# A change to a kernel

A Trainium2 kernel in raw Bass. Each change is traced through the code before it is run; then its result is given, and at the end why.

## The inputs

The reference program's inputs, by name, type and shape:

~~~text
x: float32 [128, 64, 512]
itok_B_1_198: int32 [128]
L0_cond_weights: float32 [200, 64, 64]
L0_ffn_W1: float32 [2048, 512]
L0_ffn_b1: float32 [2048]
L0_ffn_W2: float32 [512, 2048]
L0_ffn_b2: float32 [512]
~~~

## The kernel

This version passes the check below. Parts that the changes do not touch are left out, as marked.

~~~python
import concourse.bass as bass
from concourse import mybir
from concourse.alu_op_type import AluOpType as ALU
from contextlib import ExitStack
FP32 = mybir.dt.float32
FP16 = mybir.dt.float16
I32 = mybir.dt.int32
I16 = mybir.dt.int16
ACT = mybir.ActivationFunctionType
AX = mybir.AxisListType
RMAX = bass.bass_isa.ReduceOp.max
RADD = bass.bass_isa.ReduceOp.add
P = 128
def build(nc, x, cond, wcond, W1, b1, W2, b2, out):
    HALVES, _, C, _, T = x.shape
    B = cond.shape[0]
    S = wcond.shape[0]
    H = W2.shape[1] * P
    ROWS = B * C
    R = 512
    NB = ROWS // R
    RT = R // P
    KT = T // P
    HT = H // P
    WCH = 4
    HC = HT // WCH
    LOADS = 8
    THRESHOLD, QMAX, EPS = 0.05, 7.0, 1e-8
    TOP = float(2 ** 14)
    TINY = float(2.0 ** -100)
    TINY0 = float(2.0 ** -55)
    EXPONENT = 0x7F800000
    MAGIC = 1.5 * 2 ** 23
    HB = 4
    BB = R // C
    HALF = BB // 2
    DIRECT = 2
# ... lines 38 to 42 left out
    with ctx:
        def sb(name, shape, dt):
            return ctx.enter_context(nc.sbuf_tensor(name, shape, dt))
        def pb(name, shape, dt):
            return ctx.enter_context(nc.psum_tensor(name, shape, dt))
        def sem(name):
            return ctx.enter_context(nc.semaphore(name))
        NY = NB - 2
# ... lines 51 to 55 left out
        T2T = wts[:, KT * H:2 * KT * H].rearrange("p (j n) -> p j n", j=HT)
        hsp = wts[:, 2 * KT * H:].rearrange("p (a j r) -> p a j r", a=2, j=HT)
# ... lines 58 to 70 left out
        ALL = slice(0, 2)
        CUT = {0: [(slice(m, m + 1), slice(n, n + 1)) for m in (0, 1) for n in (0, 1)],
# ... lines 73 to 75 left out
        PIECES = [(b, m, n) for b in range(NB) for m, n in CUT.get(b, [(ALL, ALL)])]
        LAST_OF = {b: i for i, (b, _, _) in enumerate(PIECES)}
        BY_VECTOR = (0, 1, 3)
        def y_of(b):
            return y[:, b, :, :] if b < NY else (yx[:, :, :], psEnd[1])[b - NY]
        def y_piece(b, m, n):
            return (y_of(b) if b < NY else psEnd[b - NY]).rearrange("p (m n) t -> p m n t", m=2)[:, m, n, :]
        def q_piece(b, m, n):
            return y_piece(b, m, n).bitcast(I16).rearrange("p m n (t w) -> p m n t w", w=2)[:, :, :, :, 0]
        def x_piece(b, m, n):
            return xhalf[b][m.start] if b in xhalf else xtail[b][:, m, n, :]
        xd = yx[:, :, :]
        csp = yc[:, :, :].bitcast(FP16).rearrange("p r t -> p (r t)")\
            .rearrange("p (a k r) -> p a k r", a=2, k=KT)
        def f16(ap):
            return ap.bitcast(FP16).rearrange("p s r t -> p (s r t)")
        def flat(ap):
            return ap.rearrange("p s r t -> p (s r t)")
        w1s, w1abs, w2s = flat(y[:, 0:4, :, :]), flat(y[:, 4:8, :, :]), flat(y[:, 8:12, :, :])
        mask1, neg2, dump2 = f16(y[:, 12:14, :, :]), f16(y[:, 6:8, :, :]), f16(y[:, 0:4, :, :])
        t1_flat, t2_flat = wts[:, 0:KT * H], wts[:, KT * H:2 * KT * H]
        QUARTER = KT * H // WCH
# ... lines 98 to 103 left out
        cf1 = y[:, 4, :, :]
        dump_x = hsp[:, 0, 0:RT, :].rearrange("p j r -> p (j r)")
        def place(ap):
            return ap.rearrange("p (m n t) -> p m n t", m=2, n=2)
        t1_rows = t1_flat.bitcast(FP32).rearrange("p (w m n t) -> p w m n t", w=2, m=2, n=2)
# ... lines 109 to 119 left out
        APART = (7, 9, 10, 11, 12)
        XS = len(xtail)
# ... lines 122 to 124 left out
        def stat(n=1):
            s = [next(slots) for _ in range(n)]
            return st[:, s[0]:s[0] + n]
# ... lines 128 to 131 left out
        dl1, nd1, dl2, nd2 = stat(), stat(), stat(), stat()
# ... lines 133 to 136 left out
        xw, xwr, bxw, pxw, rxw, sxw = (stat(2) for _ in range(6))
# ... lines 138 to 146 left out
        psH = ps[:, 0:HB, :]
        psC = ps[:, HB:HB + 2, :].rearrange("p i (k r) -> p (i k) r", k=KT // 2)
        psY = ps[:, HB + 2:, :]
        psC0 = psY[:, :, :].rearrange("p i (k r) -> p (i k) r", k=KT // 2)
        psN1, psN2 = psH[:, HB - 1, :], ps[:, HB, 0:1]
        psY0 = [psY[:, 0, :], psY[:, 1, :], psH[:, 2, :], psH[:, 3, :]]
        def half_rows(half):
            return slice(half * HALF * C, (half + 1) * HALF * C)
        psEnd = [ps[:, 0:HB, :], ps[:, HB:, :]]
        cond_loaded, b1_loaded, b2_loaded = sem("cond_loaded"), sem("b1_loaded"), sem("b2_loaded")
        w1_loaded = [sem(f"w1_loaded{c}") for c in range(LOADS)]
        w2_loaded = [sem(f"w2_loaded{c}") for c in range(WCH)]
        w_gathered = [sem("w_gathered0"), sem("w_gathered1")]
        pool_waited = sem("pool_waited")
        consts_made, idx_made, ids_made = sem("consts_made"), sem("idx_made"), sem("ids_made")
        zero_made = sem("zero_made")
        diagonal_cleared, w_spread = sem("diagonal_cleared"), sem("w_spread")
        max1_part, max1_all = sem("max1_part"), sem("max1_all")
        xwb_part, xwb_all = sem("xwb_part"), sem("xwb_all")
        x0_summed = sem("x0_summed")
        mask1_made = sem("mask1_made")
        wd_gathered = [sem(f"wd_gathered{b}") for b in range(DIRECT)]
        c0_hi_made, c0_split = sem("c0_hi_made"), sem("c0_split")
        w1abs_made = sem("w1abs_made")
        relu_summed, relu2_summed = sem("relu_summed"), sem("relu2_summed")
        max2_part, max2_all = sem("max2_part"), sem("max2_all")
        sum1_part, sum1_all = sem("sum1_part"), sem("sum1_all")
        sum2_part, sum2_all = sem("sum2_part"), sem("sum2_all")
        delta1_ready, delta2_ready = sem("delta1_ready"), sem("delta2_ready")
        t1_made, t2_made = sem("t1_made"), sem("t2_made")
        n1_counted, n2_counted = sem("n1_counted"), sem("n2_counted")
        n_read, n2_read = sem("n_read"), sem("n2_read")
        xd_loaded, xdirect_loaded = sem("xd_loaded"), [sem(f"xdirect_loaded{b}") for b in range(DIRECT)]
        xw_part, xw_all, xscale_ready = sem("xw_part"), sem("xw_all"), sem("xscale_ready")
        xhi_made, x_split = sem("xhi_made"), sem("x_split")
        c_made, c_copied = sem("c_made"), sem("c_copied")
        cmax_part, cmax_all = sem("cmax_part"), sem("cmax_all")
        cscale_ready, hscale_ready = sem("cscale_ready"), sem("hscale_ready")
        chi_made, c_split = sem("chi_made"), sem("c_split")
        h_summed, g_made, hhi_made, h_split = sem("h_summed"), sem("g_made"), sem("hhi_made"), sem("h_split")
        quarters_used = sem("quarters_used")
        y_moved = sem("y_moved")
        y_summed, y_stored, y_maxed = sem("y_summed"), sem("y_stored"), sem("y_maxed")
        dve_step = sem("dve_step")
        ymax_part, ymax_all, q_ready = sem("ymax_part"), sem("ymax_all"), sem("q_ready")
        xt_loaded = [sem(f"xt_loaded{b}") for b in range(NB)]
        xt_half_loaded = {b: [sem(f"xt_half_loaded{b}_{m}") for m in (0, 1)] for b in xhalf}
        eighth_used = sem("eighth_used")
        q_rounded_vector, q_rounded, o_made = sem("q_rounded_vector"), sem("q_rounded"), sem("o_made")
# ... lines 196 to 198 left out
        def _(sp):
            def load_direct(b):
                sp.dma_start(xdirect[b].rearrange("p (m n) t -> p m n t", m=2), x_v[:, 2 * b:2 * b + 2, :, :]).then_inc(xdirect_loaded[b], 16)
            def load_half(n, half_block):
                for a in range(2):
                    sp.dma_start(xd[a * C:(a + 1) * C, :, :].rearrange("p (s n) t -> p s (n t)", s=2),
                                 x_cgs[:, bass.ds(half_block, 1), :, :].rearrange("c g s t -> c (g s) t"))\
                        .then_inc(xd_loaded, 16)
            def load_weight(to, source, pieces, loaded):
                size = KT * H // pieces
                for c in range(pieces):
                    part = slice(c * size, (c + 1) * size)
                    sp.dma_start(to[:, part], source[:, part]).then_inc(loaded[c], 16)
            load_weight(w1s, W1.rearrange("p c k h -> p (c k h)"), LOADS, w1_loaded)
            load_direct(0)
# ... lines 214 to 219 left out
            def transfers(b, m, n):
                cut = [slice(i, i + 1) for i in range(m.start, m.stop)] if b in APART else [m]
                return [(slice(2 * b + c.start, 2 * b + c.stop), x_piece(b, c, n), n) for c in cut]
            def rows_of(view, halves, n):
                return view[:, halves, n, :]
            def load_tail(b):
                for rows, to, n in transfers(b, ALL, ALL):
                    sp.dma_start(to, rows_of(x_v, rows, n)).then_inc(xt_loaded[b], 16)
            def load_half_tail(b, h):
                m = slice(h, h + 1)
                sp.dma_start(x_piece(b, m, ALL), rows_of(x_v, slice(2 * b + h, 2 * b + h + 1), ALL))\
                    .then_inc(xt_half_loaded[b][h], 16)
            sp.wait_ge(c_made, 2 * NB)
            for b in range(2):
                load_tail(b)
            sp.wait_ge(h_summed, NB * HT - HT // 2)
            load_tail(2)
            sp.wait_ge(h_summed, NB * HT)
            for b in range(3, 5):
                load_tail(b)
            sp.wait_ge(y_moved, 1)
            sp.wait_ge(y_maxed, (NB - 1) * RT)
            load_tail(5)
            sp.wait_ge(h_split, NB * HT)
            load_tail(6)
            sp.wait_ge(quarters_used, 1)
# ... lines 246 to 253 left out
            load_half_tail(11, 1)
            sp.wait_ge(y_summed, NB * RT)
            load_half_tail(12, 0)
            load_half_tail(12, 1)
# ... lines 258 to 267 left out
        def _(pool):
            def gather(b, columns):
                nc.gpsimd.tensor_copy(ids[:, :], columns).then_inc(ids_made, 1)
                pool.wait_ge(ids_made, b - DIRECT + 1)
                pool.sem_inc(pool_waited, 1)
                for j in range(BB):
                    nc.gpsimd.indirect_dma_start(
                        out=wg[:, j, :], out_offset=None, in_=w_rows[:, :],
                        in_offset=bass.IndirectOffsetOnAxis(ap=ids[:, j:j + 1], axis=0)).then_inc(w_gathered[j // HALF], 16)
            def gather_direct(b, tiles):
                for r in tiles:
                    nc.gpsimd.indirect_dma_start(
                        out=wg[:, b * RT + r, :], out_offset=None, in_=w_rows[:, :],
                        in_offset=bass.IndirectOffsetOnAxis(ap=idsd[:, b, r:r + 1], axis=0)).then_inc(wd_gathered[b], 16)
            pool.wait_ge(idx_made, 1)
            gather_direct(0, range(RT))
            gather_direct(1, range(0, 2))
            def all_max(part, count, out_ap, in_ap, all_sem):
                pool.wait_ge(part, count)
                pool.sem_inc(pool_waited, 1)
                nc.gpsimd.partition_all_reduce(out_ap, in_ap, P, RMAX).then_inc(all_sem, 1)
            def all_max_c(b):
                all_max(cmax_part, b, mr, ms, cmax_all)
            all_max(max1_part, 1, m1r, m1, max1_all)
            gather_direct(1, range(2, RT))
            pool.wait_ge(x0_summed, 1)
            all_max(xwb_part, 1, xwbr, xwb, xwb_all)
            pool.wait_ge(sum1_part, 1)
            nc.gpsimd.partition_all_reduce(rs1r, rs1s, P, RADD).then_inc(sum1_all, 1)
            pool.wait_ge(w_spread, DIRECT)
            gather(DIRECT, idx[:, DIRECT * BB:(DIRECT + 1) * BB])
            all_max(max2_part, 1, mx2r, mx2, max2_all)
            all_max_c(1)
            pool.wait_ge(sum2_part, 1)
            nc.gpsimd.partition_all_reduce(sum2r, sum2, P, RADD).then_inc(sum2_all, 1)
            all_max(xw_part, 1, xwr, xw, xw_all)
            all_max(xw_part, 2, xwr, xw, xw_all)
            def block_step(i, columns):
                all_max_c(i + 1)
                gather(i + 2, columns)
                for h in range(2):
                    all_max(xw_part, 2 * i + 1 + h, xwr, xw, xw_all)
            with pool.Fori(1, NB - 2) as i:
                pool.wait_ge(x_split, 2 * i)
                block_step(i, idx[:, bass.ds((i + 2) * BB, BB)])
            all_max_c(NB - 1)
            pool.wait_ge(ymax_part, 1)
            nc.gpsimd.partition_all_reduce(ymr, ym, P, RMAX).then_inc(ymax_all, 1)
        @block.tensor
        def _(pe):
            def condition(b, half):
                pe.wait_ge(x_split, 2 * (b - DIRECT) + half + 1)
                pe.wait_ge(c_copied, 2 * (b - 1) + half)
                for k in range(KT):
                    tk = slice(k * P, (k + 1) * P)
                    for j in range(HALF):
                        n = half * HALF + j
                        at = half * HALF + j % 2 * 2 + j // 2
                        for a in range(2):
                            last = nc.tensor.matmul(psC[:, k, j * C:(j + 1) * C], xs[:, at, tk], ws[:, a, n, :],
                                                    start=(a == 0), stop=(a == 1))
                last.then_inc(c_made, 1)
            def condition_direct(b, half, bank):
                for k in range(KT):
                    for j in range(RT // 2):
                        r = half * RT // 2 + j
                        last = nc.tensor.matmul(bank[:, k, j * P:(j + 1) * P], xdirect[b][:, r, k * P:(k + 1) * P],
                                                wdirect[:, r, :], start=True, stop=True)
                last.then_inc(c_made, 1)
            def first(b, j, wait_bank=True, wait_c=True):
                if wait_bank:
                    pe.wait_ge(g_made, HT * b + j - HB + 1)
                for k in range(KT):
                    if wait_c and j == 0 and k % (KT // 2) == 0:
                        pe.wait_ge(c_split, 2 * (b - 1) + k // (KT // 2) + 1)
                    for a in range(2):
                        last = nc.tensor.matmul(psH[:, j % HB, :], T1T[:, j // HC, k, j % HC * P:(j % HC + 1) * P],
                                                csp[:, a, k, :], start=(k == 0 and a == 0), stop=(k == KT - 1 and a == 1))
                last.then_inc(h_summed, 1)
            def second(b, r):
                pe.wait_ge(y_stored, RT * b + r - 1)
                for j in range(HT):
                    if r == 0:
                        pe.wait_ge(h_split, HT * b + j + 1)
                    for a in range(2):
                        last = nc.tensor.matmul(psY[:, r % 2, :], hsp[:, a, j, r * P:(r + 1) * P], T2T[:, j, :],
                                                start=(j == 0 and a == 0), stop=(j == HT - 1 and a == 1))
                last.then_inc(y_summed, 1)
            def quarter(ap, c, n):
                return ap[:, c * QUARTER + n * T:c * QUARTER + (n + 1) * T]
            def count1(c):
                pe.wait_ge(mask1_made, c + 1)
                for n in range(WCH):
                    last = nc.tensor.matmul(psN1, twos[:, :], quarter(mask1, c, n), start=(c == 0 and n == 0),
                                            stop=(c == WCH - 1 and n == WCH - 1))
                if c == WCH - 1:
                    last.then_inc(n1_counted, 1)
            def count2(c):
                for n in range(QUARTER // P):
                    at = c * QUARTER + n * P
                    last = nc.tensor.matmul(psN2, neg2[:, at:at + P], twos[:, 0:1], start=(c == 0 and n == 0),
                                            stop=(c == WCH - 1 and n == QUARTER // P - 1))
                if c == WCH - 1:
                    last.then_inc(n2_counted, 1)
            pe.wait_ge(consts_made, 1)
            pe.wait_ge(xdirect_loaded[0], 16)
            pe.wait_ge(w_spread, 1)
            condition_direct(0, 0, psC)
            condition_direct(0, 1, psC0)
            for c in range(WCH):
                count1(c)
            pe.wait_ge(c0_split, 2)
            for j in range(HT):
                pe.wait_ge(t1_made, j // HC + 1)
                if j == HB - 1:
                    pe.wait_ge(n_read, 1)
                first(0, j, wait_bank=j >= HB, wait_c=False)
                if j == 0:
                    pe.wait_ge(xdirect_loaded[1], 16)
                    pe.wait_ge(w_spread, 2)
                    condition_direct(1, 0, psC)
                    condition_direct(1, 1, psC0)
            pe.wait_ge(c_copied, 2)
            pe.wait_ge(g_made, HT)
            for j in range(HT):
                if j % HC == 0:
                    pe.wait_ge(t2_made, j // HC + 1)
                if j == 3 * HC:
                    for c in range(WCH):
                        count2(c)
                pe.wait_ge(h_split, j + 1)
                for r in range(RT):
                    for a in range(2):
                        last = nc.tensor.matmul(psY0[r], hsp[:, a, j, r * P:(r + 1) * P], T2T[:, j, :],
                                                start=(j == 0 and a == 0), stop=(j == HT - 1 and a == 1))
                    if j == HT - 1:
                        last.then_inc(y_summed, 1)
            for j in range(HT):
                if j in (2, 3):
                    pe.wait_ge(y_stored, j + 1)
                first(1, j)
            pe.wait_ge(n2_read, 1)
            def block_step(i):
                condition(i + 1, 0)
                second(i, 0)
                condition(i + 1, 1)
                second(i, 1)
                for r in range(2, RT):
                    second(i, r)
                for j in range(HT):
                    first(i + 1, j)
            with pe.Fori(1, NB - 1) as i:
                block_step(i)
            def last_second(r, j, last):
                for a in range(2):
                    ins = nc.tensor.matmul(psEnd[1][:, r, :], hsp[:, a, j, r * P:(r + 1) * P], T2T[:, j, :],
                                           start=(j == 0 and a == 0), stop=(last and a == 1))
                return ins
            pe.wait_ge(y_stored, RT * (NB - 1))
            pe.wait_ge(c_copied, 2 * (NB - 1))
            for j in range(3 * HT // 4):
                pe.wait_ge(h_split, HT * (NB - 1) + j + 1)
                for r in range(RT):
                    ins = last_second(r, j, False)
                if j % (HT // 4) == HT // 4 - 1:
                    ins.then_inc(quarters_used, 1)
            LATE = HT - 2
            def finish(r, from_j):
                for j in range(from_j, HT):
                    if r == 0:
                        pe.wait_ge(h_split, HT * (NB - 1) + j + 1)
                    ins = last_second(r, j, j == HT - 1)
                ins.then_inc(y_summed, 1)
            finish(0, 3 * HT // 4)
            finish(1, 3 * HT // 4)
# ... lines 443 to 449 left out
        def _(act):
            act.dma_start(condb[:, :], cond.rearrange("(a b) -> a b", a=1).to_broadcast([P, B])).then_inc(cond_loaded, 16)
            act.dma_start(b1t[:, :], b1).then_inc(b1_loaded, 16)
            def copy_c(b, half):
                act.wait_ge(c_made, 2 * b + half + 1)
                nc.scalar.activation(cf[:, :, half_rows(half)], psC[:, :, :], ACT.Copy, scale=cinv[:, half:half + 1]).then_inc(c_copied, 1)
            def copy_c_direct(b, half, bank):
                act.wait_ge(c_made, 2 * b + half + 1)
                nc.scalar.activation(cf1[:, :, half_rows(half)], bank, ACT.Copy).then_inc(c_copied, 1)
            def high_c0(half, bank):
                act.wait_ge(cscale_ready, 1)
                act.wait_ge(c_made, half + 1)
                nc.scalar.activation(csp[:, 0, :, half_rows(half)], bank, ACT.Copy, scale=s_c).then_inc(c0_hi_made, 1)
            def spread_w(b):
                act.wait_ge(wd_gathered[b], 16 * RT)
                nc.scalar.activation(wdirect[0:C, :, 0:C], wg[0:C, b * RT:(b + 1) * RT, :], ACT.Copy)
                nc.scalar.activation(wdirect[C:P, :, C:P], wg[C:P, b * RT:(b + 1) * RT, :], ACT.Copy).then_inc(w_spread, 1)
            def high_x(n, half):
                act.wait_ge(xscale_ready, n + 1)
                js = slice(half * HALF, (half + 1) * HALF)
                nc.scalar.activation(xs[:, js, :], xd, ACT.Copy, scale=sxw[:, 0:1])
                nc.scalar.activation(ws[:, 0, js, :], wg[:, js, :], ACT.Copy, scale=sxw[:, 1:2]).then_inc(xhi_made, 1)
            def high_c(b, cf=cf):
                act.wait_ge(cscale_ready, b + 1)
                act.wait_ge(c_copied, 2 * b)
                for k in (slice(0, KT // 2), slice(KT // 2, KT)):
                    nc.scalar.activation(csp[:, 0, k, :], cf[:, k, :], ACT.Copy, scale=s_c).then_inc(chi_made, 1)
            def gelu(b, j, wait_slot=True):
                act.wait_ge(h_summed, HT * b + j + 1)
                if wait_slot:
                    act.wait_ge(h_split, HT * b + j - HB + 1)
                nc.scalar.activation(g[:, j % HB, :], psH[:, j % HB, :], ACT.Gelu, bias=b1t[:, j:j + 1],
                                     scale=ascale).then_inc(g_made, 1)
            def high_h(b, j):
                act.wait_ge(g_made, HT * b + j + 1)
                nc.scalar.activation(hsp[:, 0, j, :], g[:, j % HB, :], ACT.Copy, scale=s_h).then_inc(hhi_made, 1)
            def hidden(b, beside, wait_c=True):
                act.wait_ge(hscale_ready, b + 1)
                if wait_c:
                    act.wait_ge(c_split, 2 * b)
                for j in range(HT):
                    gelu(b, j, wait_slot=j >= HB)
                    if j:
                        high_h(b, j - 1)
                    beside(j)
                high_h(b, HT - 1)
            act.wait_ge(zero_made, 1)
            nc.scalar.activation(first_gelu, zero, ACT.Gelu)
            def absolute(c):
                act.wait_ge(w1_loaded[c], 16)
                part = slice(c * QUARTER // 2, (c + 1) * QUARTER // 2)
                nc.scalar.activation(w1abs[:, part], w1s[:, part], ACT.Abs).then_inc(w1abs_made, 1)
            def relu1(c):
                part = slice(c * QUARTER, (c + 1) * QUARTER)
                nc.scalar.activation(t2_flat[:, part], w1abs[:, part], ACT.Relu, bias=nd1,
                                     accum_out=rs1[:, c:c + 1]).then_inc(relu_summed, 1)
            def relu2(c, side):
                part = slice(c * QUARTER, (c + 1) * QUARTER)
                nc.scalar.activation(dump2[:, (2 * c + side) * QUARTER:(2 * c + side + 1) * QUARTER], w2s[:, part], ACT.Relu, bias=nd2, scale=(1.0, -1.0)[side],
                                     accum_out=rs2[:, 2 * c + side:2 * c + side + 1]).then_inc(relu2_summed, 1)
            for c in range(LOADS):
                absolute(c)
            act.dma_start(b2b[:, :], b2.rearrange("(a n) -> a n", a=1).to_broadcast([P, T])).then_inc(b2_loaded, 16)
            act.wait_ge(diagonal_cleared, 1)
            spread_w(0)
            act.wait_ge(xdirect_loaded[0], 16)
            nc.scalar.activation(dump_x, xdirect[0].rearrange("p r t -> p (r t)"), ACT.Abs, accum_out=xwb[:, 0:1])\
                .then_inc(x0_summed, 1)
            act.wait_ge(delta1_ready, 1)
            act.wait_ge(w1abs_made, LOADS)
            relu1(0)
            high_c0(0, psC)
            high_c0(1, psC0)
            relu1(1)
            act.wait_ge(c_made, 2)
            spread_w(1)
            relu1(2)
            relu1(3)
            act.wait_ge(relu_summed, WCH)
            def beside_first(j):
                if j in (3, 5):
                    copy_c_direct(1, (j - 3) // 2, (psC, psC0)[(j - 3) // 2])
                if j == 11:
                    act.wait_ge(delta2_ready, 1)
                    act.wait_ge(t1_made, WCH)
                    for side in range(2):
                        relu2(0, side)
            hidden(0, beside_first, wait_c=False)
            for c in range(1, WCH):
                for side in range(2):
                    relu2(c, side)
            act.wait_ge(h_summed, HT)
            high_c(1, cf1)
            high_x(0, 0)
            hidden(1, lambda j: high_x(1, 1) if j == 5 else None)
            def block_step(i, last=False):
                act.wait_ge(h_split, HT * i + HT)
                copy_c(i + 1, 0)
                copy_c(i + 1, 1)
                high_c(i + 1)
                if not last:
                    high_x(2 * i, 0)
                hidden(i + 1, lambda j: high_x(2 * i + 1, 1) if j == 5 and not last else None)
            with act.Fori(1, NB - 2) as i:
                block_step(i)
            block_step(NB - 2, last=True)
            act.wait_ge(y_stored, RT * (NB - 1))
            nc.scalar.activation(psEnd[0], yx[:, :, :], ACT.Copy).then_inc(y_moved, 1)
            act.wait_ge(q_ready, 1)
            act.wait_ge(y_moved, 1)
            for i, piece in enumerate(PIECES):
# ... lines 561 to 563 left out
        def _(dve):
            steps = [0]
            def link(ins):
                steps[0] += 1
                ins.then_inc(dve_step, 1)
                dve.wait_ge(dve_step, steps[0])
            def bits(ap):
                return ap.bitcast(I32)
            def max_c(b, lk, cf=cf):
                dve.wait_ge(c_copied, 2 * b)
                lk(nc.vector.tensor_reduce(pm, cf, AX.X, ALU.max, apply_absolute_value=True))
                nc.vector.tensor_reduce(ms[:, 0:1], pm, AX.X, ALU.max)
                nc.vector.tensor_reduce(ms[:, 1:2], pm, AX.X, ALU.add).then_inc(cmax_part, 1)
            def scale_c(b, lk):
                dve.wait_ge(cmax_all, b)
                lk(nc.vector.tensor_scalar(bc, mr[:, 0:1], TINY, None, ALU.max))
                lk(nc.vector.tensor_scalar(bits(pc), bits(bc), EXPONENT, None, ALU.bitwise_and))
                lk(nc.vector.reciprocal(rc, pc))
                nc.vector.tensor_scalar(s_c, rc, TOP, None, ALU.mult).then_inc(cscale_ready, 1)
            def scale_h(b, lk):
                lk(nc.vector.tensor_scalar(bh, mr[:, 1:2], alpha1p, xwbr[:, 2:3], ALU.mult, ALU.add))
                lk(nc.vector.tensor_scalar(bh2, bh, TINY, None, ALU.max))
                lk(nc.vector.tensor_scalar(bits(ph), bits(bh2), EXPONENT, None, ALU.bitwise_and))
                lk(nc.vector.reciprocal(rh, ph))
                nc.vector.tensor_scalar(s_h, rh, TOP, None, ALU.mult)
                nc.vector.tensor_scalar(ascale, pc, 2.0 / TOP, alpha1, ALU.mult, ALU.mult).then_inc(hscale_ready, 1)
            def low_c(b, cf=cf):
                dve.wait_ge(cscale_ready, b + 1)
                for h in range(2):
                    dve.wait_ge(chi_made, 2 * (b - 1) + h + 1)
                    k = slice(h * KT // 2, (h + 1) * KT // 2)
                    nc.vector.scalar_tensor_tensor(out=csp[:, 1, k, :].rearrange("p k r -> p (k r)"),
                                                   in0=cf[:, k, :].rearrange("p k r -> p (k r)"), scalar=s_c,
                                                   in1=csp[:, 0, k, :].rearrange("p k r -> p (k r)"),
                                                   op0=ALU.mult, op1=ALU.subtract).then_inc(c_split, 1)
            def low_h(b, j):
                dve.wait_ge(hhi_made, HT * b + j + 1)
                nc.vector.scalar_tensor_tensor(out=hsp[:, 1, j, :], in0=g[:, j % HB, :], scalar=s_h,
                                               in1=hsp[:, 0, j, :], op0=ALU.mult, op1=ALU.subtract).then_inc(h_split, 1)
            def store_y(b, r, tile_y, bank=None):
                dve.wait_ge(y_summed, RT * b + r + 1)
                nc.vector.scalar_tensor_tensor(out=tile_y, in0=psY[:, r % 2, :] if bank is None else bank, scalar=yscale, in1=b2b[:, :],
                                               op0=ALU.mult, op1=ALU.add).then_inc(y_stored, 1)
            def max_y(b, r, tile_y, slot, wait_last=True):
                dve.wait_ge(y_stored, RT * b + r + 1)
                if wait_last:
                    dve.wait_ge(y_maxed, RT * b + r)
                nc.vector.tensor_reduce(slot, tile_y, AX.X, ALU.max, apply_absolute_value=True).then_inc(y_maxed, 1)
            def low_c0(half, bank):
                dve.wait_ge(c0_hi_made, half + 1)
                nc.vector.scalar_tensor_tensor(out=csp[:, 1, :, half_rows(half)], in0=bank, scalar=s_c,
                                               in1=csp[:, 0, :, half_rows(half)],
                                               op0=ALU.mult, op1=ALU.subtract).then_inc(c0_split, 1)
            def max_xw(n, half, b):
                dve.wait_ge(xd_loaded, 32 * n + 32)
                dve.wait_ge(w_gathered[half], 16 * HALF * (b - DIRECT) + 16 * HALF)
                js = slice(half * HALF, (half + 1) * HALF)
                nc.vector.tensor_reduce(xw[:, 0:1], xd, AX.XY, ALU.max, apply_absolute_value=True)
                nc.vector.tensor_reduce(xw[:, 1:2], wg[:, js, :], AX.XY, ALU.max, apply_absolute_value=True)\
                    .then_inc(xw_part, 1)
            def scale_xw(n, half, lk):
                dve.wait_ge(xw_all, n + 1)
                lk(nc.vector.tensor_scalar(bxw, xwr, TINY, None, ALU.max))
                lk(nc.vector.tensor_scalar(bits(pxw), bits(bxw), EXPONENT, None, ALU.bitwise_and))
                lk(nc.vector.reciprocal(rxw, pxw))
                nc.vector.tensor_scalar(sxw, rxw, TOP, None, ALU.mult).then_inc(xscale_ready, 1)
                lk(nc.vector.tensor_scalar(cinv[:, half:half + 1], pxw[:, 0:1], 1.0 / TOP, None, ALU.mult))
                lk(nc.vector.tensor_scalar(cinv[:, half:half + 1], cinv[:, half:half + 1], 1.0 / TOP, pxw[:, 1:2],
                                           ALU.mult, ALU.mult))
            def low_x(n, half):
                dve.wait_ge(xhi_made, n + 1)
                dve.wait_ge(xscale_ready, n + 1)
                js = slice(half * HALF, (half + 1) * HALF)
                def flat(ap):
                    return ap.rearrange("p b t -> p (b t)")
                low = flat(xs[C:P, js, :])
                nc.vector.scalar_tensor_tensor(out=low, in0=flat(xd[C:P, :, :]), scalar=sxw[C:P, 0:1], in1=low,
                                               op0=ALU.mult, op1=ALU.subtract)
                nc.vector.scalar_tensor_tensor(out=flat(ws[:, 1, js, :]), in0=flat(wg[:, js, :]), scalar=sxw[:, 1:2],
                                               in1=flat(ws[:, 0, js, :]), op0=ALU.mult, op1=ALU.subtract)\
                    .then_inc(x_split, 1)
# ... lines 645 to 661 left out
            link(nc.vector.tensor_scalar(idx[:, :], idt, float(C), pc64, ALU.mult, ALU.add))
            by_tile = idx[:, 0:DIRECT * BB].rearrange("p (b r s) -> p s b r", b=DIRECT, s=2)
            for s in range(2):
                side = slice(s * C, (s + 1) * C)
                last = nc.vector.tensor_copy(idsd[side, :, :], by_tile[side, s, :, :])
            last.then_inc(idx_made, 1)
            def max_w1(c):
                dve.wait_ge(w1_loaded[c], 16)
                part = slice(c * QUARTER // 2, (c + 1) * QUARTER // 2)
                return nc.vector.tensor_reduce(wm1[:, c:c + 1], w1s[:, part], AX.X, ALU.max, apply_absolute_value=True)
            for c in range(LOADS):
                last = max_w1(c)
                if c == 0:
                    dve.wait_ge(b1_loaded, 16)
                    nc.vector.tensor_reduce(xwb[:, 2:3], b1t[:, :], AX.X, ALU.max, apply_absolute_value=True)
            link(last)
            nc.vector.tensor_reduce(m1, wm1, AX.X, ALU.max).then_inc(max1_part, 1)
            dve.wait_ge(max1_all, 1)
            nc.vector.tensor_scalar(dl1, m1r, THRESHOLD, None, ALU.mult)
            link(nc.vector.tensor_scalar(nd1, m1r, -THRESHOLD, None, ALU.mult))
            dve.sem_inc(delta1_ready, 1)
            def quarter(ap, c):
                return ap[:, c * QUARTER:(c + 1) * QUARTER]
            def mask_w1(c):
                dve.wait_ge(w1abs_made, 2 * c + 2)
                nc.vector.tensor_scalar(quarter(mask1, c), quarter(w1abs, c), dl1, 0.5, ALU.is_gt, ALU.mult).then_inc(mask1_made, 1)
            def ternary1(c):
                dve.wait_ge(mask1_made, c + 1)
                nc.vector.scalar_tensor_tensor(out=quarter(t1_flat, c), in0=quarter(w1s, c), scalar=dl1, in1=quarter(mask1, c),
                                               op0=ALU.is_gt, op1=ALU.subtract).then_inc(t1_made, 1)
            mask_w1(0)
            dve.wait_ge(wd_gathered[0], 16 * RT)
            nc.vector.tensor_reduce(xwb[:, 1:2], wg[:, 0:RT, :], AX.XY, ALU.max, apply_absolute_value=True).then_inc(xwb_part, 1)
            mask_w1(1)
            mask_w1(2)
            dve.wait_ge(xwb_all, 1)
            link(nc.vector.tensor_scalar(bxw0, xwbr[:, 0:2], TINY0, None, ALU.max))
            link(nc.vector.tensor_scalar(bits(pxw0), bits(bxw0), EXPONENT, None, ALU.bitwise_and))
            link(nc.vector.tensor_scalar(pc, pxw0[:, 0:1], float(2 * C), pxw0[:, 1:2], ALU.mult, ALU.mult))
            link(nc.vector.reciprocal(rc, pc))
            nc.vector.tensor_scalar(s_c, rc, TOP, None, ALU.mult).then_inc(cscale_ready, 1)
            nc.vector.tensor_scalar(mr[:, 1:2], pc, 2.0 / P, None, ALU.mult)
            mask_w1(3)
            ternary1(0)
            dve.wait_ge(cscale_ready, 1)
            low_c0(0, psC)
            low_c0(1, psC0)
            dve.wait_ge(n1_counted, 1)
            nc.vector.tensor_reduce(n1, psN1, AX.X, ALU.add).then_inc(n_read, 1)
            ternary1(1)
            ternary1(2)
            dve.wait_ge(relu_summed, WCH)
            nc.vector.tensor_reduce(rs1s, rs1, AX.X, ALU.add).then_inc(sum1_part, 1)
            dve.wait_ge(n_read, 1)
            link(nc.vector.tensor_scalar(n1c, n1, 1.0, None, ALU.max))
            link(nc.vector.reciprocal(n1c, n1c))
            dve.wait_ge(sum1_all, 1)
            link(nc.vector.scalar_tensor_tensor(out=sm1, in0=n1, scalar=dl1, in1=rs1r, op0=ALU.mult, op1=ALU.add))
            link(nc.vector.tensor_scalar(alpha1, sm1, n1c, None, ALU.mult))
            link(nc.vector.tensor_scalar(alpha1p, alpha1, float(P), None, ALU.mult))
            scale_h(0, link)
            def max_w2(c):
                dve.wait_ge(w2_loaded[c], 16)
                return nc.vector.tensor_reduce(wm2[:, c:c + 1], quarter(w2s, c), AX.X, ALU.max, apply_absolute_value=True)
            def ternary2(c):
                link(nc.vector.tensor_scalar(quarter(neg2, c), quarter(w2s, c), nd2, None, ALU.is_lt))
                nc.vector.scalar_tensor_tensor(out=quarter(t2_flat, c), in0=quarter(w2s, c), scalar=dl2, in1=quarter(neg2, c),
                                               op0=ALU.is_gt, op1=ALU.subtract, accum_out=at2[:, c:c + 1]).then_inc(t2_made, 1)
            ternary1(3)
            low_h(0, 0)
            for c in range(WCH):
                last = max_w2(c)
                low_h(0, 2 * c + 1)
                if c < WCH - 1:
                    low_h(0, 2 * c + 2)
            link(last)
            nc.vector.tensor_reduce(mx2, wm2, AX.X, ALU.max).then_inc(max2_part, 1)
            low_h(0, 8)
            dve.wait_ge(max2_all, 1)
            nc.vector.tensor_scalar(dl2, mx2r, THRESHOLD, None, ALU.mult)
            link(nc.vector.tensor_scalar(nd2, mx2r, -THRESHOLD, None, ALU.mult))
            dve.sem_inc(delta2_ready, 1)
            dve.wait_ge(relu_summed, WCH)
            ternary2(0)
            for j in range(9, 12):
                low_h(0, j)
            ternary2(1)
            low_h(0, 12)
            ternary2(2)
            low_h(0, 13)
            max_c(1, link, cf1)
            ternary2(3)
            for j in range(14, HT):
                low_h(0, j)
            nc.vector.tensor_scalar(ph0, ph, 1.0 / TOP, None, ALU.mult)
            scale_c(1, link)
            scale_h(1, link)
            low_c(1, cf1)
            dve.wait_ge(n2_counted, 1)
            nc.vector.tensor_copy(at2[:, WCH:], psN2).then_inc(n2_read, 1)
            dve.wait_ge(t2_made, WCH)
            dve.wait_ge(n2_read, 1)
            nc.vector.tensor_reduce(sum2[:, 1:2], at2, AX.X, ALU.add)
            dve.wait_ge(relu2_summed, 2 * WCH)
            nc.vector.tensor_reduce(sum2[:, 0:1], rs2, AX.X, ALU.add).then_inc(sum2_part, 1)
            max_xw(0, 0, DIRECT)
            dve.wait_ge(sum2_all, 1)
            link(nc.vector.tensor_scalar(n2c, sum2r[:, 1:2], 1.0, None, ALU.max))
            link(nc.vector.reciprocal(n2c, n2c))
            link(nc.vector.scalar_tensor_tensor(out=sm2, in0=sum2r[:, 1:2], scalar=dl2, in1=sum2r[:, 0:1], op0=ALU.mult, op1=ALU.add))
            link(nc.vector.tensor_scalar(alpha2, sm2, n2c, None, ALU.mult))
            link(nc.vector.tensor_scalar(yscale, ph0, alpha2, None, ALU.mult))
            scale_xw(0, 0, link)
            dve.wait_ge(b2_loaded, 16)
            def hidden_step(i, lk, last_block):
                lk(nc.vector.tensor_scalar(yscale, ph, 1.0 / TOP, alpha2, ALU.mult, ALU.mult))
                for j in range(HT):
                    low_h(i + 1, j)
                    if last_block:
                        continue
                    if j == 1:
                        max_xw(2 * i + 1, 1, i + 2)
                    if j == 3:
                        scale_xw(2 * i + 1, 1, lk)
                    if j == 6:
                        low_x(2 * i + 1, 1)
            def block_step(i, tile_y, slot, lk, last_block=False):
                store_y(i, 0, tile_y(0))
                max_y(i, 0, tile_y(0), slot(0))
                max_c(i + 1, lk)
                scale_c(i + 1, lk)
                scale_h(i + 1, lk)
                store_y(i, 1, tile_y(1))
                low_c(i + 1)
                max_y(i, 1, tile_y(1), slot(1))
                if not last_block:
                    max_xw(2 * i, 0, i + 2)
                store_y(i, 2, tile_y(2))
                max_y(i, 2, tile_y(2), slot(2))
                if not last_block:
                    scale_xw(2 * i, 0, lk)
                    low_x(2 * i, 0)
                store_y(i, 3, tile_y(3))
                max_y(i, 3, tile_y(3), slot(3))
                hidden_step(i, lk, last_block)
            def tiles_of(b):
                return lambda r: y_of(b)[:, r, :], lambda r: ymax[:, RT * b + r:RT * b + r + 1]
            tile_y, slot = tiles_of(0)
            for r in range(RT):
                store_y(0, r, tile_y(r), psY0[r])
            for r in range(RT):
                max_y(0, r, tile_y(r), slot(r), wait_last=r > 0)
            low_x(0, 0)
            hidden_step(0, link, False)
            STEPS = 19
            start = steps[0] - STEPS
            with dve.Fori(1, NY) as i:
                done = [0]
                def lk(ins):
                    done[0] += 1
                    ins.then_inc(dve_step, 1)
                    dve.wait_ge(dve_step, STEPS * i + (start + done[0]))
                block_step(i, lambda r: y[:, bass.ds(i, 1), r, :].rearrange("p s t -> p (s t)"),
                           lambda r: ymax[:, bass.ds(RT * i + r, 1)], lk)
                assert done[0] == STEPS, done
            steps[0] += STEPS * (NY - 1)
            block_step(NB - 2, *tiles_of(NB - 2), link, last_block=True)
            tile_y, slot = tiles_of(NB - 1)
            for r in range(RT):
                store_y(NB - 1, r, tile_y(r), tile_y(r))
                max_y(NB - 1, r, tile_y(r), slot(r))
# ... lines 833 to 837 left out
            def rounded(i):
                nc.vector.tensor_scalar(y_piece(*PIECES[i]), y_piece(*PIECES[i]), qi, MAGIC, ALU.mult, ALU.add)\
                    .then_inc(q_rounded_vector, 1)
            def added(i):
                b = PIECES[i][0]
                if i in BY_VECTOR:
                    dve.wait_ge(q_rounded_vector, BY_VECTOR.index(i) + 1)
                else:
                    dve.wait_ge(q_rounded, i + 1 - sum(v < i for v in BY_VECTOR))
                if b in xhalf:
                    dve.wait_ge(xt_half_loaded[b][PIECES[i][1].start], 16)
                else:
                    dve.wait_ge(xt_loaded[b], 32 if b in APART else 16)
                nc.vector.scalar_tensor_tensor(out=x_piece(*PIECES[i]), in0=q_piece(*PIECES[i]), scalar=qs, in1=x_piece(*PIECES[i]),
                                               op0=ALU.mult, op1=ALU.add).then_inc(o_made, 1)
# ... lines 853 to 859 left out
_INS = ['x', 'itok_B_1_198', 'L0_cond_weights', 'L0_ffn_W1', 'L0_ffn_b1', 'L0_ffn_W2', 'L0_ffn_b2']
def kernel(**inputs):
# ... lines 862 to 868 left out
    for name in _INS:
# ... lines 870 to 880 left out
        args.append(nc.dram_tensor(f"in_{name}", a.shape, _mybir.dt.from_np(a.dtype), kind="ExternalInput").ap())
    out = nc.dram_tensor("out_0", arrays["in_x"].shape, FP32, kind="ExternalOutput").ap()
# ... lines 883 to 886 left out
~~~

## The check

Each version is built for the chip and then run in the instruction-level simulator with its race detector on. The run must end, and the outputs must be finite and agree with the reference within bounds. A version can fail by a data race, a semaphore race, a deadlock, NaN or inf, wrong values, a read of memory that it has not written, or a refusal by the build. The simulator fills memory that was never written with NaN and refuses most reads of bytes that still belong to an earlier tile.

## Change 1, to the kernel above

~~~diff
--- before.py
+++ after.py
@@ -174,6 +174,7 @@
         sum2_part, sum2_all = sem("sum2_part"), sem("sum2_all")
         delta1_ready, delta2_ready = sem("delta1_ready"), sem("delta2_ready")
         t1_made, t2_made = sem("t1_made"), sem("t2_made")
+        t1_begun = sem("t1_begun")
         n1_counted, n2_counted = sem("n1_counted"), sem("n2_counted")
         n_read, n2_read = sem("n_read"), sem("n2_read")
         xd_loaded, xdirect_loaded = sem("xd_loaded"), [sem(f"xdirect_loaded{b}") for b in range(DIRECT)]
@@ -298,9 +299,9 @@
             gather(DIRECT, idx[:, DIRECT * BB:(DIRECT + 1) * BB])
             all_max(max2_part, 1, mx2r, mx2, max2_all)
             all_max_c(1)
+            all_max(xw_part, 1, xwr, xw, xw_all)
             pool.wait_ge(sum2_part, 1)
             nc.gpsimd.partition_all_reduce(sum2r, sum2, P, RADD).then_inc(sum2_all, 1)
-            all_max(xw_part, 1, xwr, xw, xw_all)
             all_max(xw_part, 2, xwr, xw, xw_all)
             def block_step(i, columns):
                 all_max_c(i + 1)
@@ -378,7 +379,10 @@
                 count1(c)
             pe.wait_ge(c0_split, 2)
             for j in range(HT):
-                pe.wait_ge(t1_made, j // HC + 1)
+                if j == 0:
+                    pe.wait_ge(t1_begun, 1)
+                else:
+                    pe.wait_ge(t1_made, j // HC + 1)
                 if j == HB - 1:
                     pe.wait_ge(n_read, 1)
                 first(0, j, wait_bank=j >= HB, wait_c=False)
@@ -388,8 +392,22 @@
                     condition_direct(1, 0, psC)
                     condition_direct(1, 1, psC0)
             pe.wait_ge(c_copied, 2)
-            pe.wait_ge(g_made, HT)
-            for j in range(HT):
+            def second_of_first(j, r):
+                for a in range(2):
+                    last = nc.tensor.matmul(psY0[r], hsp[:, a, j, r * P:(r + 1) * P], T2T[:, j, :],
+                                            start=(j == 0 and a == 0), stop=(j == HT - 1 and a == 1))
+                if j == HT - 1:
+                    last.then_inc(y_summed, 1)
+            pe.wait_ge(t2_made, 1)
+            for j in range(2):
+                pe.wait_ge(h_split, j + 1)
+                for r in range(2):
+                    second_of_first(j, r)
+            for r in range(2, RT):
+                pe.wait_ge(g_made, HT - RT + r + 1)
+                for j in range(2):
+                    second_of_first(j, r)
+            for j in range(2, HT):
                 if j % HC == 0:
                     pe.wait_ge(t2_made, j // HC + 1)
                 if j == 3 * HC:
@@ -397,14 +415,10 @@
                         count2(c)
                 pe.wait_ge(h_split, j + 1)
                 for r in range(RT):
-                    for a in range(2):
-                        last = nc.tensor.matmul(psY0[r], hsp[:, a, j, r * P:(r + 1) * P], T2T[:, j, :],
-                                                start=(j == 0 and a == 0), stop=(j == HT - 1 and a == 1))
-                    if j == HT - 1:
-                        last.then_inc(y_summed, 1)
+                    second_of_first(j, r)
             for j in range(HT):
                 if j in (2, 3):
-                    pe.wait_ge(y_stored, j + 1)
+                    pe.wait_ge(y_stored, j - 1)
                 first(1, j)
             pe.wait_ge(n2_read, 1)
             def block_step(i):
@@ -529,17 +543,15 @@
             def beside_first(j):
                 if j in (3, 5):
                     copy_c_direct(1, (j - 3) // 2, (psC, psC0)[(j - 3) // 2])
-                if j == 11:
-                    act.wait_ge(delta2_ready, 1)
-                    act.wait_ge(t1_made, WCH)
-                    for side in range(2):
-                        relu2(0, side)
             hidden(0, beside_first, wait_c=False)
-            for c in range(1, WCH):
+            act.wait_ge(delta2_ready, 1)
+            act.wait_ge(t1_made, WCH)
+            for c in range(WCH):
+                if c == WCH - 1:
+                    act.wait_ge(h_summed, HT)
+                    high_c(1, cf1)
                 for side in range(2):
                     relu2(c, side)
-            act.wait_ge(h_summed, HT)
-            high_c(1, cf1)
             high_x(0, 0)
             hidden(1, lambda j: high_x(1, 1) if j == 5 else None)
             def block_step(i, last=False):
@@ -685,10 +697,12 @@
             def mask_w1(c):
                 dve.wait_ge(w1abs_made, 2 * c + 2)
                 nc.vector.tensor_scalar(quarter(mask1, c), quarter(w1abs, c), dl1, 0.5, ALU.is_gt, ALU.mult).then_inc(mask1_made, 1)
-            def ternary1(c):
+            def ternary1(c, tiles=slice(0, HC), made=t1_made):
+                def part(ap):
+                    return quarter(ap, c).rearrange("p (k h) -> p k h", k=KT)[:, :, tiles.start * P:tiles.stop * P]
                 dve.wait_ge(mask1_made, c + 1)
-                nc.vector.scalar_tensor_tensor(out=quarter(t1_flat, c), in0=quarter(w1s, c), scalar=dl1, in1=quarter(mask1, c),
-                                               op0=ALU.is_gt, op1=ALU.subtract).then_inc(t1_made, 1)
+                nc.vector.scalar_tensor_tensor(out=part(t1_flat), in0=part(w1s), scalar=dl1, in1=part(mask1),
+                                               op0=ALU.is_gt, op1=ALU.subtract).then_inc(made, 1)
             mask_w1(0)
             dve.wait_ge(wd_gathered[0], 16 * RT)
             nc.vector.tensor_reduce(xwb[:, 1:2], wg[:, 0:RT, :], AX.XY, ALU.max, apply_absolute_value=True).then_inc(xwb_part, 1)
@@ -702,10 +716,11 @@
             nc.vector.tensor_scalar(s_c, rc, TOP, None, ALU.mult).then_inc(cscale_ready, 1)
             nc.vector.tensor_scalar(mr[:, 1:2], pc, 2.0 / P, None, ALU.mult)
             mask_w1(3)
-            ternary1(0)
+            ternary1(0, slice(0, 1), t1_begun)
             dve.wait_ge(cscale_ready, 1)
             low_c0(0, psC)
             low_c0(1, psC0)
+            ternary1(0, slice(1, HC))
             dve.wait_ge(n1_counted, 1)
             nc.vector.tensor_reduce(n1, psN1, AX.X, ALU.add).then_inc(n_read, 1)
             ternary1(1)
@@ -757,6 +772,8 @@
             scale_c(1, link)
             scale_h(1, link)
             low_c(1, cf1)
+            max_xw(0, 0, DIRECT)
+            scale_xw(0, 0, link)
             dve.wait_ge(n2_counted, 1)
             nc.vector.tensor_copy(at2[:, WCH:], psN2).then_inc(n2_read, 1)
             dve.wait_ge(t2_made, WCH)
@@ -764,14 +781,13 @@
             nc.vector.tensor_reduce(sum2[:, 1:2], at2, AX.X, ALU.add)
             dve.wait_ge(relu2_summed, 2 * WCH)
             nc.vector.tensor_reduce(sum2[:, 0:1], rs2, AX.X, ALU.add).then_inc(sum2_part, 1)
-            max_xw(0, 0, DIRECT)
             dve.wait_ge(sum2_all, 1)
             link(nc.vector.tensor_scalar(n2c, sum2r[:, 1:2], 1.0, None, ALU.max))
             link(nc.vector.reciprocal(n2c, n2c))
             link(nc.vector.scalar_tensor_tensor(out=sm2, in0=sum2r[:, 1:2], scalar=dl2, in1=sum2r[:, 0:1], op0=ALU.mult, op1=ALU.add))
             link(nc.vector.tensor_scalar(alpha2, sm2, n2c, None, ALU.mult))
             link(nc.vector.tensor_scalar(yscale, ph0, alpha2, None, ALU.mult))
-            scale_xw(0, 0, link)
+            low_x(0, 0)
             dve.wait_ge(b2_loaded, 16)
             def hidden_step(i, lk, last_block):
                 lk(nc.vector.tensor_scalar(yscale, ph, 1.0 / TOP, alpha2, ALU.mult, ALU.mult))
@@ -807,11 +823,10 @@
             def tiles_of(b):
                 return lambda r: y_of(b)[:, r, :], lambda r: ymax[:, RT * b + r:RT * b + r + 1]
             tile_y, slot = tiles_of(0)
-            for r in range(RT):
+            for r in (2, 3, 0, 1):
                 store_y(0, r, tile_y(r), psY0[r])
             for r in range(RT):
                 max_y(0, r, tile_y(r), slot(r), wait_last=r > 0)
-            low_x(0, 0)
             hidden_step(0, link, False)
             STEPS = 19
             start = steps[0] - STEPS
~~~

### Trace

1. Diff, in order.
- New semaphore `t1_begun`.
- Pool: first `all_max(xw_part, 1, ...)` moves before the `sum2` reduce.
- PE: j=0 waits `t1_begun` instead of `t1_made` 1.
- PE: the second matmuls of block 0 start on j=0,1 into `psY0`, waiting `g_made` per bank instead of `HT` at once.
- PE: `first(1, 2/3)` waits `y_stored` 1/2 instead of 3/4.
- ACT: `relu2(0)` leaves `hidden(0)`; `high_c(1, cf1)` goes before `relu2(3)`.
- DVE: `ternary1` gains a tile slice; quarter 0 is cut in two.
- DVE: `max_xw(0,0)`, `scale_xw(0,0)` move before the sum2 part, and `low_x(0,0)` before the stores.
- DVE: stores of block 0 run in order 2, 3, 0, 1; the `max_y` loop keeps 0..3.

2. Sizes. `RT` = 512/128 = 4, `HB` = 4, `WCH` = 4. The printed calls reach `low_h(0, 2c+2)`, 8, 9..13 and `range(14, HT)`, consistent with HT = 16 and HC = 4. `psH` is banks 0–3, `psC` 4–5, `psY` 6–7. `psY0` is banks 6, 7, 2, 3.

3. `ternary1` split. A quarter holds KT·HC·P elements, so `"p (k h) -> p k h"` gives h = HC·P = 512. Slices 0:128 and 128:512 cover it, and match `T1T[:, j // HC, k, j % HC * P:...]`. Only the second half increments `t1_made`, so the total stays 4. PE j=0 reads only tile 0 after `t1_begun`; j=1 waits `t1_made` 1. All operands are SBUF and start at partition 0. Coverage and synchronization agree.

4. Is bank 3 still held by `psN1` when PE moves on? `if j == HB - 1: pe.wait_ge(n_read, 1)` remains, and the j=0..2 matmuls use banks 0–2. `condition_direct(1, ...)` follows `c0_split` 2, so the readers of banks 4–7 have finished.

5. Early second matmuls. `c_copied` 2 says that both `copy_c_direct(1, ...)` reads of banks 4–7 ended, so r=0,1 may write banks 6 and 7. For r=2 the wait is `g_made` 16−4+2+1 = 15, which is gelu j=14, the last reader of bank 2. For r=3 it is 16, gelu j=15 and bank 3. Each bank gets start only at j=0,a=0 and stop at j=15,a=1; no two groups share a bank. `T2T` tiles 0..3 are covered by `t2_made` 1, tile 4 by the wait at j=4. `count2` still follows `t2_made` 4.

6. ACT move. `relu2` writes `dump2`, the bytes of `w1s`, after `t1_made` 4, hence after the readers. `high_c(1, cf1)` overwrites `csp` after `h_summed` 16 and waits `cscale_ready` 2. DVE reaches that after the sixteen `low_h`, which need `hidden(0)` only. DVE `low_c` gets both `chi_made` before ACT turns to `relu2(3)`. No cycle.

7. Pool and DVE around xw. DVE runs `max_xw(0,0)` (`xw_part` 1), then waits `xw_all` 1; Pool has that reduce right after `all_max_c(1)` and before its `sum2_part` wait. DVE then gives `sum2_part`. The order agrees on both sides. The number of `link` calls before `start = steps[0] - STEPS` is unchanged. The first `xd` load is in left-out lines, so its wait cannot be examined.

8. `low_x(0,0)` waits `xhi_made` 1 from ACT `high_x(0,0)`, which needs `xscale_ready` 1, given earlier by DVE. ACT stands after `relu2(3)` and before `hidden(1)`, with nothing from the stores in its path. `sxw` is overwritten only at j=3 of `hidden_step`, later. Closed.

9. Do the PE waits fit the store order 2, 3, 0, 1? `first(1,2)` with `y_stored` 1 follows the store of tile 2, which frees bank 2. `first(1,3)` with 2 follows tile 3, bank 3. `second(1,0)` waits 4+0−1 = 3, so tile 0 has left bank 6; `second(1,1)` waits 4, so tile 1 has left bank 7. The stores themselves wait `y_summed` 3, 4, 1, 2 for tiles 2, 3, 0, 1; since PE increments in r order, each suffices.

10. Does the read side on DVE fit that order? `store_y` ends in `.then_inc(y_stored, 1)`, so the count after each store is: tile 2 → 1, tile 3 → 2, tile 0 → 3, tile 1 → 4. Then
`dve.wait_ge(y_stored, RT * b + r + 1)` in `max_y(0, r, ...)`:
- r=0: waits 1, but tile 0 is written by the third store.
- r=1: waits 2, but tile 1 is written by the fourth.
- r=2: waits 3, and tile 2 is there at 1.
- r=3: waits 4, fine.
Formerly tile r was store r+1, so each wait named its own producer.

11. Might something else order store 0 before `max_y(0,0)`? `wait_last=r > 0` omits the `y_maxed` wait for r=0. For r=1 it waits `y_maxed` 1, an increment of `max_y(0,0)`, not of a store. `low_x(0,0)`, whose waits formerly stood near, is now ahead of the stores, and in any case stood after the maxima. No `link` lies between the stores and the maxima. For `max_y(0, 0)`, what remains is queue order alone. The Trainium skill's VectorE page states that the per-op drain does not make a same-engine read-after-write safe without a semaphore. It also says that one intervening DVE op removed the stale read in its measurement, and here store 1 intervenes for tile 0. That measurement is no semaphore ordering, however. The kernel's `link` after dependent DVE ops, and the very wait in `max_y`, show that this dependence is meant to be ordered by a count.

12. The `y_stored` total is still 4 per block, so later waits, and the loop with stores in natural order, are unaffected. The fault is confined to block 0, tile 0.

13. Weighing. The bank, count and deadlock checks close. The reordered stores leave `y[:, 0, 0, :]` written by one DVE instruction and read by a later one with its wait satisfied two stores too early. A race detector that orders by semaphore should meet this at `max_y(0, 0)`. Values would probably look right in the simulator otherwise, so the expected report is a data race in SBUF on DVE; the main doubt is whether same-queue order is accepted there.

Verdict before the run: it fails with a data race (chance of passing: 10 in 100).

### Result

The version failed with a data race.

~~~text
RaceCondition: Single-core race (core 0)
READ(y) without proper synchronization with prior op WRITE(y) which is DVE instruction #132, but this READ is only synchronized with DVE instructions through #130.
Prior Instruction I-2238 : DVE TensorScalarPtr wait:S[y_summed]>=1 out=[dt.float32@y_set:[[28672, 128], [1, 512]]] in=[dt.float32@ps_set+3072:[[4096, 128], [1, 512]], dt.float32@st_set+97:[[128, 128], [1, 1]], dt.float32@b2b_set:[[512, 128], [1, 512]]] op0=AluOpType.mult reverse0=False op1=AluOpType.add reverse1=False apply_transpose=False is_tensor_scalar_addr=False is_scalar_tensor_tensor=True is_tensor_tensor_scan=False negate_second_output=False  update:S[y_stored]++1
Current Instruction I-2242 : DVE TensorReduce wait:S[y_stored]>=1 out=[dt.float32@ymax_set:[[64, 128], [1, 1]]] in=[dt.float32@y_set:[[28672, 128], [1, 512]]] op=AluOpType.max axis=AxisListType.X apply_absolute_value=True  update:S[y_maxed]++1
~~~

## Trying a fix

Steps 10 and 11 found it: DVE instruction #132 is the third block 0 store, reading `ps_set+3072` (bank 6, tile 0). `TensorReduce` waits `y_stored` 1, covering only #130, tile 2's store. Waiting for all four before the maxima cures it and keeps both orders.

~~~diff
--- before.py
+++ after.py
@@ -826,4 +826,5 @@
             for r in (2, 3, 0, 1):
                 store_y(0, r, tile_y(r), psY0[r])
+            dve.wait_ge(y_stored, RT)
             for r in range(RT):
                 max_y(0, r, tile_y(r), slot(r), wait_last=r > 0)
~~~

Each block 0 store adds one, so `y_stored` reaches 4 before any maximum and every tile is then written. All four increments come from stores already issued, which wait only on `y_summed`, so no cycle arises. No total changes, nor does the number of `link` calls. The risk is a second fault hidden by this stop, in block 0's moved `low_x`, in the loops after it, or in left-out loads; the printed counts show none. Chance of passing: 87 in 100.

The patched version passed the check.

The pass confirms that counting all four block 0 stores before the maxima removes the race, and that the check meets no second fault; it was not run on a chip. The patch cures the fault and keeps the store order of the change and the old order of the maxima. It asks slightly more than needed: `max_y(0, 0)` needs a count of 3, so its possible overlap with tile 1's store is given up. The printed code shows no other place to mend.

## Why change 1 failed

The rule behind the message: a DVE read after a DVE write needs a semaphore wait that covers the write, or an explicit drain. Before the change, `for r in range(RT)` made tile r store r+1, so the wait in `max_y` named its own producer. The Trainium skill's VectorE page says that one intervening DVE op removed the stale read it measured; one stands between each write and its read here, so chip harm is unclear (not run).

The trace in hindsight. The forecast of a data race was right. Step 10 decided it, and no run speaks against steps 10 and 13. The result settles step 13's doubt: order on the DVE queue alone is not accepted, and the report falls at `max_y(0, 0)` as that step foresaw. The message does not name tile 1. Its `y_stored` count is too low, as step 10 says, but `max_y(0, 1)` also waits for `y_maxed` 1, which `max_y(0, 0)` gives after the store of tile 1 in queue order. No run shows a fault at tile 1. The added wait gives the count of 4 in any case. The first load of `xd` in step 7 rested on left-out lines, as that step says; step 3 relies on `T1T`, whose definition is also left out. The patched version passed with both in place.

To carry over. When a change reorders producers that increment one shared counter, recompute for every consumer which producer its wait value now names, including consumers on the same VectorE queue.
